# A change to a kernel

A Trainium2 kernel in raw Bass. Each change is traced through the code before it is run; then its result is given, and at the end why.

## The inputs

From the reference program:

~~~python
kernel_name = 'mk_adaln_d1_jaxref_r8_f7d8bc'
~~~

The reference program's inputs, by name, type and shape:

~~~text
L0_attn_x: float32 [16, 512, 128]
L0_attn_Win: float32 [128, 256]
L0_attn_bin_: float32 [256]
L0_attn_Bp: float32 [256, 16]
L0_attn_Cp: float32 [16, 256]
L0_attn_Dp: float32 [256]
L0_attn_Wout: float32 [256, 128]
L0_attn_bout: float32 [128]
L0_ffn_Wr: float32 [128, 8]
L0_ffn_br: float32 [8]
L0_ffn_W1: float32 [8, 128, 512]
L0_ffn_b1: float32 [8, 512]
L0_ffn_g1: float32 [8, 512]
L0_ffn_be1: float32 [8, 512]
L0_ffn_W2: float32 [8, 512, 128]
L0_ffn_b2: float32 [8, 128]
L0_ffn_g2: float32 [8, 128]
L0_ffn_be2: float32 [8, 128]
L0_c: float32 [16, 128]
L0_wmod: float32 [128, 768]
~~~

## The kernel

This version passes the check below. Parts that the changes do not touch are left out, as marked.

~~~python
from contextlib import ExitStack
import concourse.bass as bass
from concourse import mybir
def adaln_ssm_moe_kernel(nc, x_in, win_in, bin_in, bp_in, cp_in, dp_in, wout_in, bout_in, wr_in, br_in,
                         w1_in, b1_in, g1_in, be1_in, w2_in, b2_in, g2_in, be2_in, c_in, wmod_in, out):
    F32, F32R, BF16 = mybir.dt.float32, mybir.dt.float32r, mybir.dt.bfloat16
    I32, U32 = mybir.dt.int32, mybir.dt.uint32
    ALU = mybir.AluOpType
    ACT = mybir.ActivationFunctionType
    AX = mybir.AxisListType.X
    B, L, D = x_in.shape
    P = 128
    J = L // P
    T = B * L
    NT = T // P
    DI, NS = bp_in.shape
    CI = DI // P
    E, _, F = w1_in.shape
    CF = F // P
    TOPK = 2
    EPS = 1e-5
    DECAY = 0.9
    REGION = T + P
    EXPERT_TILES = TOPK * NT + E - 1
    SPARE = E * REGION
    NSPARE = EXPERT_TILES - TOPK * NT
    ROW = D + 2
    NOWHERE = 65536.0
    ROUND1_BATCHES = 4
    GROUP_ENDS = (ROUND1_BATCHES, 7, 10, 13, 14, 15, 16)
    ROUND1 = (ROUND1_BATCHES * J * TOPK * P - E * (P - 1)) // P
    ROUND2 = EXPERT_TILES - ROUND1
    assert ROUND1 % 8 == 0 and GROUP_ENDS[-1] == B and max(ROUND1, ROUND2) <= P
    assert D == P and B % 8 == 0 and E * CF == 4 * J * TOPK
    x_v = x_in.rearrange("b l d -> (b l) d").rearrange("(n p) d -> p n d", p=P)
    out_v = out.rearrange("b l d -> (b l) d").rearrange("(n p) d -> p n d", p=P)
    rows_d = nc.dram_tensor("expert_rows", (SPARE + NSPARE * P, ROW), F32, kind="Internal").ap()
    results_d = nc.dram_tensor("expert_results", (TOPK * T, D), F32, kind="Internal").ap()
    results_v = results_d.rearrange("(n p k) d -> p n (k d)", p=P, k=TOPK)
# ... lines 40 to 42 left out
    with ExitStack() as ctx:
        def sb(name, shape, dt=F32):
            return ctx.enter_context(nc.sbuf_tensor(name, shape, dt))
        def sem(name):
            return ctx.enter_context(nc.semaphore(name))
        bank = [ctx.enter_context(nc.psum_tensor(f"bank{n}", [P, 512], F32)) for n in range(8)]
        X = sb("X", [P, NT, D])
        W1hi = sb("W1hi", [P, E, F], F32R)
        W1lo = sb("W1lo", [P, E, F], F32R)
        W2 = sb("W2", [P, E * CF, D])
        SLOTS = 8
        shifts = sb("shifts", [P, SLOTS, 3 * D])
        shifts_flat = shifts[:].rearrange("p n d -> p (n d)")
        gb_rows = sb("gb_rows", [P, B, D])
        win = sb("win", [P, DI])
# ... lines 58 to 64 stand in the diff
        dcol = sb("dcol", [P, CI])
        boutc = sb("boutc", [P, 1])
# ... lines 67 to 92 left out
        b1hi = sb("b1hi", [E, F], F32R)
        b1_parts = sb("b1_parts", [P, E, F], F32R)
# ... lines 95 to 101 stand in the diff
        eps = sb("eps", [P, 1])
        root_of_eps = sb("root_of_eps", [P, 1])
# ... lines 104 to 107 left out
        token = sb("token", [P, NT])
        padding = sb("padding", [P, ROW])
# ... lines 110 to 117 left out
        assert L == F
# ... lines 119 to 126 left out
        nm = [sb(f"nm_{q}", [P, 2 * J]) for q in range(2)]
        ve12, sq12, hv12, rs12, nm12 = [sb(f"{name}_12", [P, 2, J]) for name in ("ve", "sq", "hv", "rs", "nm")]
        n2 = [sb(f"n2_{q}", [P, J, D]) for q in range(2)]
        h2T = [sb(f"h2T_{q}", [P, L]) for q in range(2)]
        RING = 5
        rows_ring = sb("rows_ring", [P, RING, J, ROW])
        rows = [rows_ring[:, k, :, :] for k in range(RING)]
        logit = [sb(f"logit_{q}", [P, J, E]) for q in range(2)]
        best = sb("best", [P, NT, 8])
        besti = [sb(f"besti_{q}", [P, J, 8], U32) for q in range(2)]
        hot = [sb(f"hot_{q}", [P, J, TOPK, E]) for q in range(2)]
        hots = [sb(f"hots_{q}", [P, J + 1, E], BF16) for q in range(2)]
        region = sb("region", [P, E], BF16)
        placed = [sb(f"placed_{q}", [P, J, TOPK, E]) for q in range(2)]
        slot = [sb(f"slot_{k}", [P, J, TOPK], I32) for k in range(RING)]
        GROUPS = len(GROUP_ENDS)
        EE = GROUPS * E
        cnt = sb("cnt", [P, EE])
        cnt_i = sb("cnt_i", [P, GROUPS, E], I32)
        nt_i = sb("nt_i", [P, EE], I32)
        nt_f = sb("nt_f", [P, EE])
        ends = sb("ends", [P, EE])
        ones_e = sb("ones_e", [P, EE])
        jump = sb("jump", [P, EE])
        step_of = sb("step_of", [P, EE])
        begin_row = sb("begin_row", [P, EE + 1])
        W1E = 2
        w1_raw = [shifts_flat[:, q * W1E * F:(q + 1) * W1E * F].rearrange("p (e f) -> p e f", e=W1E) for q in range(2)]
# ... lines 155 to 158 left out
        past = sb("past", [P, EE])
        hop = sb("hop", [P, EE])
        full = sb("full", [P, E + EE])
        own_turn = sb("own_turn", [P, 1])
        spread = sb("spread", [P, 2, P])
        tile_e = sb("tile_e", [P, EXPERT_TILES])
        experts = sb("experts", [P, EXPERT_TILES], I32)
        tile_row = sb("tile_row", [P, EXPERT_TILES], I32)
        hrow = [sb(f"hrow_{n}", [P, ROW])[:] for n in range(SLOTS)]
# ... lines 168 to 170 left out
        rT = h2T
# ... lines 172 to 180 left out
        vs = [wmod[:, (2 + n) * D:(3 + n) * D] for n in range(4)] + [sb(f"vs_{n}", [P, D])[:] for n in range(4, VS)]
        second_gains = [t[0:E, :] for t in vs[VS - 2:]]
# ... lines 183 to 189 stand in the diff
        EARLY = EXPERT_TILES // 8 + 1 - EARLY_TURN
        FIRST_COMBINED = 50
# ... lines 192 to 202 left out
        def tiles_for(b):
            return GROUP_ENDS[[b < end for end in GROUP_ENDS].index(True)] * J * TOPK + E - 1
# ... lines 205 to 243 left out
        small_loaded = sem("small_loaded")
# ... lines 245 to 255 left out
        gb_stored, gb_loaded, b1_stored = sem("gb_stored"), sem("gb_loaded"), sem("b1_stored")
        (n1_ready, t1_done, h1T_ready, xi0_done, xi1_done, xi0_ready, xi1_ready, z_done,
# ... lines 258 to 267 stand in the diff
        newton = [[sem(f"{what}{n}_ready") for what in ("sq", "hv", "rs")] for n in range(2)]
        cube_ready = sem("cube_ready")
        stats_ready, first_stats_ready, first_mv_ready = sem("stats_ready"), sem("first_stats_ready"), sem("first_mv_ready")
        rows_stored = [sem(f"rows_stored{k}") for k in range(RING)]
        sums_done, sums_copied, sums_stored, sums_loaded, w2_ready = (
            sem("sums_done"), sem("sums_copied"), sem("sums_stored"), sem("sums_loaded"), sem("w2_ready"))
        count_done, counts_ready, table_step, spread_ready, spread_done, table_ready, padding_stored = (
            sem("count_done"), sem("counts_ready"), sem("table_step"), sem("spread_ready"), sem("spread_done"),
            sem("table_ready"), sem("padding_stored"))
        hrow_loaded = [sem(f"hrow_loaded{n}") for n in range(SLOTS)]
        (t3_done, h3hi_ready, h3lo_ready, h_done, r_ready, tr_done, rT_ready, y_done, stf_ready, v0_ready, v_ready, sty_ready,
         vg_ready, vs_ready, y_ready, target_ready) = [sem(n) for n in (
             "t3_done", "h3hi_ready", "h3lo_ready", "h_done", "r_ready", "tr_done", "rT_ready", "y_done", "stf_ready", "v0_ready",
             "v_ready", "sty_ready", "vg_ready", "vs_ready", "y_ready", "target_ready")]
# ... lines 282 to 310 left out
        def run(step, first):
            for s in range(first, LAST1 + 1):
                step(s, s % 2, s // 2, s % RING)
# ... lines 314 to 318 left out
        def tiles(b):
            return bass.ds(b * J, J)
        @block.sync
        def _(sp):
# ... lines 323 to 326 left out
            sp.dma_start(win[:], win_in).then_inc(small_loaded, 16)
            sp.dma_start(wout[:], wout_in.rearrange("(c p) d -> p c d", p=P)).then_inc(small_loaded, 16)
            sp.dma_start(bp[:], bp_in.rearrange("(c p) s -> p c s", p=P)).then_inc(small_loaded, 16)
            sp.dma_start(cp[:], cp_in).then_inc(small_loaded, 16)
# ... lines 331 to 337 stand in the diff
            sp.dma_start(be1r[:], be1_in.rearrange("e (c p) -> (e c) p", p=P)).then_inc(gains_loaded, 16)
# ... lines 339 to 364 left out
            sp.dma_start(means[:, 0:E, :], sums_d[1:2].broadcast_to([P, E, D])).then_inc(sums_loaded, 16)
# ... lines 366 to 368 left out
            sp.dma_start(b1_parts[0:1, :, :].bitcast(F32), b1hi[:].bitcast(F32)).then_inc(b1_stored, 16)
            sp.dma_start(b1_parts[1:2, :, :].bitcast(F32), b1lo[:].bitcast(F32)).then_inc(b1_stored, 16)
            sp.wait_ge(dve_setup, SETUP_PADDING)
            for n in range(NSPARE):
                sp.dma_start(rows_d[SPARE + n * P:SPARE + (n + 1) * P, :], padding[:]).then_inc(spare_stored, 16)
# ... lines 374 to 382 left out
            row_of, expert_of = {}, {}
# ... lines 384 to 397 left out
            for k in range(RING):
                sp.wait_ge(rows_stored[k], stored(ROUND1_BATCHES, k))
            def load_rows(i, n):
                sp.dma_start(hrow[n], rows_d[bass.ds(row_of[i], P), :]).then_inc(hrow_loaded[n], 16)
            SHIFT_LAG = SLOTS // 2
            def load_shifts(i):
# ... lines 404 to 411 left out
                sp.dma_start(shift_rows[ring(i)], shifts_d[bass.ds(expert_of[i], 1), :].broadcast_to([P, 3 * D])).then_inc(shifts_loaded[shift_lane(i)], 16)
            def load_next(i):
                if i % AT_ONCE == 0:
                    load_row_numbers(i)
                sp.wait_ge(t3_done, i + 1 - SLOTS)
                sp.wait_ge(target_ready, i + 1 - SLOTS)
# ... lines 418 to 424 left out
            def store_padding(e):
# ... lines 426 to 431 left out
                sp.dma_start(rows_d[bass.ds(count_of[e] + e * REGION, P), :], padding[:]).then_inc(padding_stored, 16)
# ... lines 433 to 440 left out
            for k in range(RING):
                sp.wait_ge(rows_stored[k], stored(B, k))
# ... lines 443 to 446 left out
            def load_early(b):
# ... lines 448 to 451 left out
                sp.dma_start(early01[b % 2], results_v[:, tiles(b), :]).then_inc(early_loaded[b % 2], 16)
            def store_early(b):
                sp.wait_ge(early_out_ready, (b + 1) * J)
                sp.dma_start(out_v[:, tiles(b), :], X[:, tiles(b), :]).then_inc(out_stored, 16)
# ... lines 456 to 476 left out
            def load_late(b):
                results_of(tiles_for(b))
                sp.dma_start(late01[b], results_v[:, tiles(b), :]).then_inc(late_loaded[b], 16)
# ... lines 480 to 492 left out
            def store_late(b):
                sp.wait_ge(late_out_ready, b - EARLY + 1)
                sp.dma_start(out_v[:, tiles(b), :], X[:, tiles(b), :]).then_inc(out_stored, 16)
# ... lines 496 to 506 left out
        def _(pool):
            nc.gpsimd.iota(offs[:], pattern=[[1, P]], base=0, channel_multiplier=-1).then_inc(pool_consts, 1)
            nc.gpsimd.iota(iota_ei[:], pattern=[[1, E]], base=0, channel_multiplier=0).then_inc(pool_consts, 1)
            nc.gpsimd.iota(token_i[:], pattern=[[TOPK * P, NT]], base=0, channel_multiplier=TOPK).then_inc(pool_consts, 1)
# ... lines 511 to 514 left out
            for n in range(E // W1E):
                part = slice(n * W1E, (n + 1) * W1E)
                pool.wait_ge(w1_loaded[n % 2], n // 2 * 16 + 16)
                PIECES = 4
                width = F // PIECES
                for m in range(PIECES):
                    cut = slice(m * width, (m + 1) * width)
                    nc.gpsimd.tensor_copy(W1hi[:, part, cut], w1_raw[n % 2][:, :, cut]).then_inc(w1hi_ready, 1)
                for m in range(PIECES):
                    cut = slice(m * width, (m + 1) * width)
                    pool.wait_ge(w1hi_ready, n * PIECES + m + 1)
                    ins = nc.gpsimd.tensor_tensor(W1lo[:, part, cut], w1_raw[n % 2][:, :, cut], W1hi[:, part, cut], ALU.subtract)
                ins.then_inc(w1lo_ready, 1)
            def rows_of(b):
                pool.wait_ge(rows_ready, b + 1)
                pool.wait_ge(ids_ready, b + 1)
                pool.wait_ge(slot_ready, b + 1)
                pool.nop(nofuse=True)
            def store_rows(q, n):
                nc.gpsimd.indirect_dma_start(
                    out=rows_d, out_offset=bass.IndirectOffsetOnAxis(ap=slot[q][:, n // TOPK, n % TOPK:n % TOPK + 1], axis=0),
                    in_=rows[q][:, n // TOPK, :], in_offset=None).then_inc(rows_stored[q], 16)
            def store_batch(b, q):
                rows_of(b)
                for n in range(J * TOPK):
                    store_rows(q, n)
            def add_shift(i):
# ... lines 542 to 546 left out
            def store_results(i):
                k = ring(i)
                pool.wait_ge(target_ready, i + 1)
# ... lines 550 to 554 left out
                nc.gpsimd.indirect_dma_start(
                    out=results_d, out_offset=bass.IndirectOffsetOnAxis(ap=target[i % TARGETS][:], axis=0),
                    in_=y[k], in_offset=None, bounds_check=TOPK * T - 1, oob_is_err=False,
# ... lines 558 to 597 left out
        def _(act):
            act.wait_ge(c_loaded, 16)
            nc.scalar.activation(c_act[:], c_sb[:], ACT.Silu).then_inc(act_setup, 1)
            act.wait_ge(dve_setup, SETUP_PADDING)
            for e in range(E):
                ins = nc.scalar.activation(b1_parts[:, e, :], padding[:, 0:1].broadcast_to([P, F]), ACT.Copy)
            ins.then_inc(b1_zeroed, 1)
            def split_b1():
                act.wait_ge(gains_loaded, 48)
                act.wait_ge(dve_setup, SETUP_PADDING)
                nc.scalar.activation(b1hi[:], b1f[:], ACT.Copy).then_inc(act_setup, 1)
                nc.scalar.activation(onesr[:], onesf[:], ACT.Copy).then_inc(act_setup, 1)
# ... lines 610 to 615 left out
            def mixer_step(s, q, e, k):
# ... lines 617 to 621 left out
                if on(s - 2, B):
                    act.wait_ge(t2_done, s - 1)
                    nc.scalar.activation(h2T[q][:], bank[6][:], ACT.Identity, bias=mod[:, 3, bass.ds(s - 2, 1)],
                                         scale=mod[:, 4, bass.ds(s - 2, 1)]).then_inc(h2T_ready, 1)
# ... lines 626 to 640 left out
                if on(s - 2, B):
                    act.wait_ge(back_done, s - 1)
# ... lines 643 to 650 stand in the diff
                                         scale=mod[:, 2, bass.ds(s, 1)]).then_inc(mix_ready, 1)
                if on(s - 1, B):
                    normalise(s - 1, n2[1 - q], 0, rs[q], nm[q], range(J // 2, J)).then_inc(n2_ready, 1)
# ... lines 654 to 660 left out
            def early_y0g(b, j):
# ... lines 662 to 667 left out
                nc.scalar.activation(y0g[b % 2][:, j, :], early01[b % 2][:, j, 0:D], ACT.Copy,
# ... lines 669 to 676 left out
            def expert_step(s, n):
                q = n % 2
                if on(s + 1, EXPERT_TILES):
                    act.wait_ge(t3_done, s + 2)
                    nc.scalar.activation(h3hi[1 - q][:], bank[7 - q][:, 0:P], ACT.Copy).then_inc(h3hi_ready, 1)
# ... lines 682 to 691 left out
                if on(s - 1, EXPERT_TILES):
                    act.wait_ge(tr_done, s)
                    nc.scalar.activation(rT[1 - q][:], bank[3 * q][:], ACT.Copy).then_inc(rT_ready, 1)
                if on(s - 6, EXPERT_TILES) and not direct(s - 6):
# ... lines 696 to 699 left out
                    nc.scalar.activation(vs[(s - 6) % VS], vg[q][:], ACT.Copy, scale=rse[q][:, 1:2]).then_inc(vs_ready, 1)
# ... lines 701 to 711 left out
            def write_late(b):
                act.wait_ge(late_total_done, b - EARLY + 1)
                nc.scalar.activation(X[:, tiles(b), :], late_total[b], ACT.Copy).then_inc(late_out_ready, 1)
# ... lines 715 to 724 left out
        def _(dve):
            vec = nc.vector
            done = [0]
            def mark(ins):
                ins.then_inc(dve_setup, 1)
                done[0] += 1
            dve.wait_ge(pool_consts, 5)
            vec.tensor_scalar(ident[:], offs[:], 0.0, None, ALU.is_equal)
# ... lines 733 to 735 left out
            vec.tensor_copy(token[:], token_i[:])
            vec.tensor_scalar(own_tile[:], offs[:, 0:1], -1.0, None, ALU.mult)
            vec.memset(begin_row[:, EE:EE + 1], float(SPARE))
            vec.memset(hots[0][:, J, :], 0.0)
            vec.tensor_scalar(region[0:P // 2, :], iota_ei[0:P // 2, :], float(REGION // P - 1), None, ALU.mult)
            vec.tensor_scalar(region[P // 2:P, :], iota_ei[P // 2:P, :], float(REGION // P + 1), None, ALU.mult)
            vec.memset(onesf[:], 1.0)
            vec.memset(ones_e[:], 1.0)
            vec.memset(eps[:], EPS)
            mark(vec.memset(padding[:], 0.0))
            dve.wait_ge(dve_setup, 1)
            mark(vec.memset(padding[:, D:D + 1], NOWHERE))
            assert done[0] == SETUP_PADDING
            dve.wait_ge(pe_setup, 1)
            mark(vec.tensor_copy(cT[:], bank[0][:, 0:B]))
            assert done[0] == SETUP_CT
            def first_mods():
# ... lines 753 to 757 left out
                mark(vec.tensor_scalar(mod[:, 4, :], m[:, 4, :], 1.0, None, ALU.add))
                assert done[0] == SETUP_MOD
                vec.tensor_scalar(mod_sign[:], m[:, 2, :], 0.0, 2.0, ALU.is_ge, ALU.mult)
                mark(vec.tensor_scalar(gb_sign[:], bank[4][0:B, D:2 * D], 0.0, 2.0, ALU.is_ge, ALU.mult))
                dve.wait_ge(dve_setup, 5)
                vec.tensor_scalar(mod_sign[:], mod_sign[:], -1.0, None, ALU.add)
                mark(vec.tensor_scalar(gb_sign[:], gb_sign[:], -1.0, None, ALU.add))
                dve.wait_ge(dve_setup, 6)
                vec.tensor_tensor(mod_abs[:], mod_sign[:], m[:, 2, :], ALU.mult)
                mark(vec.tensor_tensor(gb_abs[:], gb_sign[:], bank[4][0:B, D:2 * D], ALU.mult))
                dve.wait_ge(dve_setup, 7)
                vec.scalar_tensor_tensor(mod[:, 2, :], mod_abs[:], 0.25, mod_sign[:], ALU.max, ALU.mult)
                mark(vec.scalar_tensor_tensor(gb_raw[:], gb_abs[:], 0.25, gb_sign[:], ALU.max, ALU.mult))
                assert done[0] == SETUP_GB
            def gains_setup():
                dve.wait_ge(pe_setup, 4)
                vec.tensor_copy(g1T[:], bank[7][:, 0:E * CF])
                vec.tensor_scalar(be1_g1m[:, :, 1], bank[7][:, 0:E * CF], 1.0 / F, None, ALU.mult)
                mark(vec.tensor_copy(be1_g1m[:, :, 0], bank[7][:, E * CF:2 * E * CF]))
                assert done[0] == SETUP_SUMS
                dve.wait_ge(act_setup, 2)
                mark(vec.tensor_tensor(b1lo[:], b1f[:], b1hi[:], ALU.subtract))
# ... lines 780 to 782 left out
                dve.wait_ge(table_step, ticks[0])
            def table_step_done(ins):
                ins.then_inc(table_step, 1)
                ticks[0] += 1
            def ends_of(parts):
                table_step_done(vec.tensor_tensor_scan(ends[:, 0:parts], ones_e[:, 0:parts], nt_f[:, 0:parts], 0.0, ALU.mult, ALU.add))
            def passed(parts):
                vec.tensor_scalar(past[:, 0:parts], ends[:, 0:parts], own_tile[:], None, ALU.is_le)
                table_step_done(vec.scalar_tensor_tensor(hop[:, 0:parts], ends[:, 0:parts], own_tile[:], jump[:, 0:parts], ALU.is_le, ALU.mult))
            def own_sums(parts):
                vec.tensor_reduce(own_e[:], past[:, 0:parts], axis=AX, op=ALU.add)
                table_step_done(vec.tensor_reduce(own_hop[:], hop[:, 0:parts], axis=AX, op=ALU.add))
            def own_first_row():
                table_step_done(vec.scalar_tensor_tensor(own_row[:], own_tile[:], float(P), own_hop[:], ALU.mult, ALU.add))
            def spread_out():
                vec.tensor_scalar(spread[:, 0, :], ident[:], own_e[:], None, ALU.mult)
                ins = vec.tensor_scalar(spread[:, 1, :], ident[:], own_row[:], None, ALU.mult)
                ins.then_inc(spread_ready, 1)
            def round1_table(s, m):
# ... lines 802 to 808 left out
                if n == 0:
                    table_step_done(vec.tensor_scalar(nt_i[:, 0:E], cnt_i[:, 0, :], P.bit_length() - 1, None, ALU.logical_shift_right))
# ... lines 811 to 829 left out
            def round2_table(n):
# ... lines 831 to 845 left out
                if n == 5:
                    vec.tensor_tensor(nt_f[:], full[:, E:E + EE], full[:, 0:EE], ALU.subtract)
                    table_step_done(vec.scalar_tensor_tensor(
                        begin_row[:, 0:EE].rearrange("p (g e) -> p g e", e=E), full[:, 0:EE].rearrange("p (g e) -> p g e", e=E), float(P),
                        base_e[:].rearrange("p (o e) -> p o e", o=1).broadcast_to([P, GROUPS, E]), ALU.mult, ALU.add))
                if n == 6:
                    table_step_done(vec.tensor_tensor(step_of[:], begin_row[:, 1:EE + 1], begin_row[:, 0:EE], ALU.subtract))
                if n == 7:
                    ends_of(EE)
                    table_step_done(vec.scalar_tensor_tensor(jump[:], nt_f[:], -float(P), step_of[:], ALU.mult, ALU.add))
                if n == 8:
                    passed(EE)
                if n == 9:
                    own_sums(EE)
                if n == 10:
                    vec.tensor_reduce(own_turn[:], past[:, E - 1:EE - E:E], axis=AX, op=ALU.add)
                    own_first_row()
                if n == 11:
                    vec.tensor_tensor(own_row[:], own_row[:], begin_row[:, 0:1], ALU.add)
                    table_step_done(vec.scalar_tensor_tensor(own_e[:], own_turn[:], -float(E), own_e[:], ALU.mult, ALU.add))
# ... lines 866 to 872 stand in the diff
            def first_stats(b, j):
# ... lines 874 to 888 left out
            def table_link(ins):
                table_step_done(ins)
# ... lines 891 to 907 left out
            def scale_w2(s, m):
                n = (s - W2_FROM) * W2_PIECES + m
                if 0 <= n < E * CF:
                    if n == 0:
                        dve.wait_ge(sums_loaded, 16)
                    ins = vec.scalar_tensor_tensor(W2[:, n:n + 1, :], W2[:, n:n + 1, :], g1T[:, n:n + 1],
# ... lines 914 to 922 left out
            def mixer_step(s, q, e, k):
                p = 1 - q
                both = slice(0 if on(s - 1, B) else J, 2 * J if on(s + 2, B) else J)
# ... lines 926 to 928 left out
                k3 = (k - 3) % RING
# ... lines 930 to 937 left out
                    copy_sums(0)
# ... lines 939 to 948 stand in the diff
                    dve.wait_ge(logit_ready, c + 1)
                    dve.nop(nofuse=True)
                    for j in range(J):
                        ins = vec.max(best[:, c * J + j, :], logit[p][:, j, :])
                    ins.then_inc(best_ready, 1)
                scale_w2(s, 1)
                round1_table(s, 1)
                if on(c, B):
                    dve.wait_ge(best_ready, c + 1)
                    dve.nop(nofuse=True)
                    for j in range(J):
                        ins = vec.max_index(besti[p][:, j, :], best[:, c * J + j, :], logit[p][:, j, :])
# ... lines 961 to 963 left out
                if on(c, B):
                    dve.wait_ge(besti_ready, c + 1)
                    vec.tensor_tensor(
                        hot[p][:], iota_e[:].rearrange("p (a b e) -> p a b e", a=1, b=1).broadcast_to([P, J, TOPK, E]),
                        besti[p][:, :, 0:TOPK].rearrange("p j (k o) -> p j k o", o=1).broadcast_to([P, J, TOPK, E]),
                        ALU.is_equal).then_inc(hot_ready, 1)
                    if on(c - RING, B):
                        dve.wait_ge(rows_stored[k3], stored(c, k3))
                    vec.tensor_copy(rows[k3][:, :, D], token[:, tiles(c)])
                    dve.wait_ge(hot_ready, c + 1)
                    vec.tensor_tensor(hots[p][:, 0:J, :], hot[p][:, :, 0, :], hot[p][:, :, 1, :], ALU.add).then_inc(hots_ready, 1)
                if on(a, B):
                    xa = X[:, tiles(a), :]
                    dve.wait_ge(mix_done, s)
                    vec.tensor_tensor(xa, xa, bank[5][:].rearrange("p (j d) -> p j d", j=J), ALU.add).then_inc(x1_ready, 1)
                if on(c, B):
                    vec.tensor_copy(rows[k3][:, :, D + 1], besti[p][:, :, 0]).then_inc(ids_ready, 1)
                if on(a, B):
                    dve.wait_ge(x1_ready, s)
                    dve.nop(nofuse=True)
                    for j in range(J):
# ... lines 985 to 1026 left out
                if any_norm:
# ... lines 1028 to 1030 left out
                    if on(s - 3, B):
                        dve.wait_ge(n2_ready, s - 2)
# ... lines 1033 to 1040 left out
                if on(c, B):
                    dve.wait_ge(rank_done, c + 1)
                    if c in GROUP_ENDS[:-1]:
                        vec.tensor_copy(cnt_i[:, GROUP_ENDS.index(c), :], bank[7][:, COUNTS])
# ... lines 1045 to 1051 stand in the diff
                    first_mv(s + 3)
                refine(0)
# ... lines 1054 to 1058 left out
                if on(c, B):
                    dve.wait_ge(placed_ready, c + 1)
                    with nc.allow_low_precision(reason="one whole number below 2**24 and zeros"):
                        vec.tensor_reduce(slot[k3][:], placed[p][:], axis=AX, op=ALU.add).then_inc(slot_ready, 1)
# ... lines 1063 to 1074 left out
            dve.wait_ge(small_loaded, 16 * 9)
# ... lines 1076 to 1079 left out
            mark(vec.tensor_reduce(ccol[:], cpT[:], axis=AX, op=ALU.add))
            dve.wait_ge(dve_setup, SETUP_GB + 2)
            vec.tensor_scalar(fcol[:], dcol[:], -DECAY, None, ALU.mult)
            mark(vec.tensor_tensor(ecol[:], ccol[:], dcol[:], ALU.add))
# ... lines 1084 to 1087 left out
            mark(ins)
# ... lines 1089 to 1093 left out
            dve.wait_ge(best_ready, B)
            vec.tensor_tensor(lead[:], best[:, :, 0], best[:, :, 1], ALU.subtract).then_inc(lead_ready, 1)
            dve.wait_ge(table_ready, 1)
            def target_of(i, n):
                dve.wait_ge(hrow_loaded[n], (i + SLOTS - n) * (16 // SLOTS))
                if i >= TARGETS:
                    dve.wait_ge(results_stored[pair(i - TARGETS)], 16 * pair_uses(i - TARGETS))
                vec.tensor_scalar(target[i % TARGETS][:], hrow[n][:, D + 1:D + 2], tile_e[:, i:i + 1],
                                  hrow[n][:, D:D + 1], ALU.not_equal, ALU.add).then_inc(target_ready, 1)
            def last_y(i, p):
                k = ring(i)
                dve.wait_ge(vg_ready, i + 1)
                dve.wait_ge(rse_ready, i + 4)
                if last_user(i) is not None:
# ... lines 1108 to 1110 left out
            def expert_step(s, n):
                q, p = n % 2, 1 - n % 2
                if s == TABLE2_STEPS + 1:
                    dve.wait_ge(spread_done, 2)
# ... lines 1115 to 1117 left out
                if on(s - 3, EXPERT_TILES):
                    k3 = ring(s - 3)
# ... lines 1120 to 1122 left out
                    vec.scalar_tensor_tensor(wide(v0[p]), wide(bank[4 + p][:, 0:D]), rse[q][:, 0:1],
                                             wide(shift_rows[k3][:, 0:D]), ALU.mult, ALU.add).then_inc(v0_ready, 1)
# ... lines 1125 to 1172 left out
            def early_sum(b, j):
# ... lines 1174 to 1176 left out
                ins = vec.scalar_tensor_tensor(ysum[b % 2][:, j, :], early01[b % 2][:, j, D:2 * D],
                                               gate[:, 1, b * J + j:b * J + j + 1], y0g[b % 2][:, j, :], ALU.mult, ALU.add)
                ins.then_inc(early_sum_ready, 1)
            def late_sum(b, groups):
                for j in groups:
# ... lines 1182 to 1186 left out
                    ins = vec.scalar_tensor_tensor(ysum[b % 2][:, j, :], late01[b][:, j, D:2 * D],
# ... lines 1188 to 1208 left out
            for h in range(2):
# ... lines 1210 to 1213 left out
                vec.tensor_tensor(late_gb[LAST][:, part, :], ysum[LAST % 2][:, part, :],
                                  gb_rows[:, LAST:B, :].broadcast_to([P, HALF, D]), ALU.mult).then_inc(last_gb_ready, 1)
# ... lines 1216 to 1218 left out
        def _(pe):
            mm, tr = nc.tensor.matmul, nc.tensor.transpose
            pe.wait_ge(dve_setup, SETUP_PADDING)
            pe.wait_ge(act_setup, 1)
            tr(bank[0][:, 0:B], c_act[:], ident[0:B, 0:B]).then_inc(pe_setup, 1)
# ... lines 1224 to 1231 left out
            mm(bank[4][0:B, D:2 * D], cT[:], wmod[:, 5 * D:6 * D], start=True, stop=True).then_inc(pe_setup, 1)
            keep_busy(3)
            pe.wait_ge(small_loaded, 16 * 9)
# ... lines 1235 to 1238 left out
            def gains():
                pe.wait_ge(gains_loaded, 48)
                tr(bank[7][:, 0:E * CF], g1r[:], ident[0:E * CF, 0:E * CF])
                tr(bank[7][:, E * CF:2 * E * CF], be1r[:], ident[0:E * CF, 0:E * CF]).then_inc(pe_setup, 1)
# ... lines 1243 to 1253 left out
            def transpose_batch(to, of):
                for j in range(J):
                    ins = tr(bank[to][:, j * P:(j + 1) * P], of(j), ident[:])
                return ins
            def mixer_step(s, q, e, k):
                p = 1 - q
                if on(s, B):
                    pe.wait_ge(h1T_ready, s + 1)
                    mm(bank[1][:], win[:, 0:P], h1T[q][:], start=True, stop=True).then_inc(xi0_done, 1)
                    mm(bank[2][:], win[:, P:2 * P], h1T[q][:], start=True, stop=True).then_inc(xi1_done, 1)
# ... lines 1264 to 1266 left out
                if on(s - 2, B):
                    pe.wait_ge(n2_ready, s - 1)
                    if on(s - 3, B):
# ... lines 1270 to 1283 stand in the diff
                        mm(acc[:, j + 1:J, :], ones[:], hots[p][:, j:j + 1, :].broadcast_to([P, J - 1 - j, E]),
                           start=False, stop=False)
                    if on(s - 4, B):
                        pe.wait_ge(carry_ready, s - 3)
                    mm(acc, ones[:], hots[p][:, J:J + 1, :].broadcast_to([P, J, E]),
# ... lines 1289 to 1291 left out
                if on(s, B):
                    pe.wait_ge(xi0_ready, s + 1)
                    mm(bank[3][:], wz[:, 0, :], xi[q][:, 0, :], start=True, stop=False)
                    pe.wait_ge(xi1_ready, s + 1)
                    mm(bank[3][:], wz[:, 1, :], xi[q][:, 1, :], start=False, stop=False)
                    mm(bank[3][:, 1:L], wv[:, 0, :], xi[q][:, 0, 0:L - 1], start=False, stop=False)
                    mm(bank[3][:, 1:L], wv[:, 1, :], xi[q][:, 1, 0:L - 1], start=False, stop=True).then_inc(z_done, 1)
# ... lines 1299 to 1301 left out
                if on(s - 2, B):
                    pe.wait_ge(h2T_ready, s - 1)
# ... lines 1304 to 1312 stand in the diff
                if on(s - SUMS_FROM, E):
                    sums_of(s - SUMS_FROM)
            run(mixer_step, FIRST1)
            pe.wait_ge(carry_ready, B)
            pe.wait_ge(x1_ready, B)
            mm(bank[5][:, 0:E], ones[:], hots[B % 2][:, J, :], start=True, stop=True).then_inc(count_done, 1)
            pe.wait_ge(placed_ready, B)
            pe.wait_ge(rows_ready, B)
# ... lines 1321 to 1325 left out
            def load_expert(i):
                _, values = nc.values_load_multi_w_load_instructions(
                    experts[0:1, i:i + 1], engines=(mybir.EngineType.PE,), min_val=0, max_val=E - 1,
                    skip_runtime_bounds_check_because="a count of experts, cut off at E - 1")
                expert_of[i] = values[0]
            def expert_step(s, n):
                q, p = n % 2, 1 - n % 2
                if on(s + 1, EXPERT_TILES):
                    row_slot = (n + 1) % SLOTS
                    pe.wait_ge(hrow_loaded[row_slot], (s + 1 + SLOTS - row_slot) * (16 // SLOTS))
                    tr(bank[6 + p][:, 0:P], hrow[row_slot][:, 0:D], ident[:]).then_inc(t3_done, 1)
                if on(s, EXPERT_TILES):
                    e = expert_of[s]
                    h = bank[1 + q][:].rearrange("p (o f) -> p o f", o=1)
                    pe.wait_ge(h3lo_ready, s + 1)
                    if on(s - 2, EXPERT_TILES):
                        pe.wait_ge(r_ready, s - 1)
                    mm(h, onesr[:], b1_parts[:, bass.ds(e, 1), :], start=True, stop=False)
                    mm(h, h3hi[q][:], W1hi[:, bass.ds(e, 1), :], start=False, stop=False)
                    mm(h, h3hi[q][:], W1lo[:, bass.ds(e, 1), :], start=False, stop=False)
                    mm(h, h3lo[q][:], W1hi[:, bass.ds(e, 1), :], start=False, stop=True).then_inc(h_done, 1)
                if on(s + 1, EXPERT_TILES):
                    load_expert(s + 1)
                if on(s - 1, EXPERT_TILES):
                    pe.wait_ge(r_ready, s)
                    for ch in range(CF):
                        ins = tr(bank[3 * q][:, ch * P:(ch + 1) * P], r[p][:, ch * P:(ch + 1) * P], ident[:])
                    ins.then_inc(tr_done, 1)
                if on(s - 2, EXPERT_TILES):
                    e2 = expert_of[s - 2]
                    acc = bank[4 + q][:, 0:D].rearrange("p (o d) -> p o d", o=1)
                    pe.wait_ge(rT_ready, s - 1)
                    if on(s - 4, EXPERT_TILES):
# ... lines 1359 to 1365 stand in the diff
                    ins.then_inc(y_done, 1)
# ... lines 1367 to 1371 left out
            for b in range(EARLY, LAST):
                mm(late_total[b], ident[:], X[:, tiles(b), :], start=True, stop=False)
            for b in range(EARLY, LAST):
                pe.wait_ge(late_gb_ready, b - EARLY + 1)
                mm(late_total[b], ident[:], late_gb[b], start=False, stop=True).then_inc(late_total_done, 1)
# ... lines 1377 to 1395 left out
~~~

## The check

Each version is built for the chip and then run in the instruction-level simulator with its race detector on. The run must end, and the outputs must be finite and agree with the reference within bounds. A version can fail by a data race, a semaphore race, a deadlock, NaN or inf, wrong values, a read of memory that it has not written, or a refusal by the build. The simulator fills memory that was never written with NaN and refuses most reads of bytes that still belong to an earlier tile.

## Change 1, to the kernel above

~~~diff
--- before.py
+++ after.py
@@ -58,7 +58,6 @@
         wout = sb("wout", [P, CI, D])
         wz = sb("wz", [P, CI, D])
         wv = sb("wv", [P, CI, D])
-        wr = sb("wr", [P, E])
         br = sb("br", [P, E])
         wmod = sb("wmod", [P, 6 * D])
         bcol = sb("bcol", [P, CI])
@@ -95,7 +94,9 @@
         onesr = sb("onesr", [P, P], F32R)
         onesf = sb("onesf", [P, P])
         offs = sb("offs", [P, P], I32)
-        ident = sb("ident", [P, P])
+        WIDE = P + E
+        ident_wr = sb("ident_wr", [P, WIDE])
+        ident, wr = ident_wr[:, 0:P], ident_wr[:, P:WIDE]
         before = sb("before", [P, P], BF16)
         ones = sb("ones", [P, P], BF16)
         decay = sb("decay", [P, L])
@@ -183,7 +184,11 @@
         TARGETS = 32
         target = [sb(f"target_{n}", [P, 1], I32) for n in range(TARGETS)]
         gate = sb("gate", [P, TOPK, NT])
-        COUNTS = slice(2 * J * E, 2 * J * E + E)
+        ACC = slice(WIDE, WIDE + J * E)
+        COUNTS = slice(WIDE + J * E, WIDE + J * E + E)
+        TABLE = WIDE + J * E + E
+        back = bank[6][:, 0:(J - 1) * WIDE].rearrange("p (j c) -> p j c", c=WIDE)
+        back_last = bank[7][:, 0:WIDE].rearrange("p (j c) -> p j c", c=WIDE)
         y0g = n1
         ysum = n2
         EARLY_TURN = 6
@@ -258,10 +263,10 @@
          scan_ready, mix_ready, mix_done) = [sem(n) for n in (
              "n1_ready", "t1_done", "h1T_ready", "xi0_done", "xi1_done", "xi0_ready", "xi1_ready", "z_done",
              "scan_ready", "mix_ready", "mix_done")]
-        (x1_ready, n2_ready, t2_done, h2T_ready, back_done, logit_done, rows_ready, logit_ready, best_ready,
+        (x1_ready, n2_ready, t2_done, h2T_ready, back_done, rows_ready, logit_ready, best_ready,
          besti_ready, hot_ready, hots_ready, carry_ready, rank_done, placed_ready, slot_ready,
          ids_ready) = [sem(n) for n in (
-             "x1_ready", "n2_ready", "t2_done", "h2T_ready", "back_done", "logit_done", "rows_ready", "logit_ready",
+             "x1_ready", "n2_ready", "t2_done", "h2T_ready", "back_done", "rows_ready", "logit_ready",
              "best_ready", "besti_ready", "hot_ready", "hots_ready", "carry_ready", "rank_done",
              "placed_ready", "slot_ready", "ids_ready")]
         mv_ready, ve_ready, guess_ready, nm_ready = [sem(n) for n in ("mv_ready", "ve_ready", "guess_ready", "nm_ready")]
@@ -331,7 +336,7 @@
             sp.dma_start(bcol[:], bin_in.rearrange("(c p) -> p c", p=P), allow_slow_non_contiguous=True).then_inc(small_loaded, 16)
             sp.dma_start(dcol[:], dp_in.rearrange("(c p) -> p c", p=P), allow_slow_non_contiguous=True).then_inc(small_loaded, 16)
             sp.dma_start(boutc[:], bout_in.rearrange("(p o) -> p o", o=1), allow_slow_non_contiguous=True).then_inc(small_loaded, 16)
-            sp.dma_start(wr[:], wr_in).then_inc(small_loaded, 16)
+            sp.dma_start(wr, wr_in).then_inc(small_loaded, 16)
             sp.dma_start(br[:], br_in.rearrange("(o e) -> o e", o=1).broadcast_to([P, E])).then_inc(small_loaded, 16)
             sp.dma_start(X[:, J:NX, :], x_v[:, J:NX, :]).then_inc(x_loaded[0], 16)
             sp.dma_start(g1r[:], g1_in.rearrange("e (c p) -> (e c) p", p=P)).then_inc(gains_loaded, 16)
@@ -643,8 +648,8 @@
                     k2 = (k - 2) % RING
                     if on(s - 2 - RING, B):
                         act.wait_ge(rows_stored[k2], stored(s - 2, k2))
-                    nc.scalar.activation(rows[k2][:, :, 0:D], bank[6][:].rearrange("p (j d) -> p j d", j=J),
-                                         ACT.Copy).then_inc(rows_ready, 1)
+                    nc.scalar.activation(rows[k2][:, 0:J - 1, 0:D], back[:, :, 0:D], ACT.Copy)
+                    nc.scalar.activation(rows[k2][:, J - 1:J, 0:D], back_last[:, :, 0:D], ACT.Copy).then_inc(rows_ready, 1)
                 if on(s, B):
                     act.wait_ge(scan_ready, s + 1)
                     nc.scalar.activation(mixT[q][:], scan[q][:], ACT.Identity, bias=ga_bout[:, bass.ds(s, 1)],
@@ -866,7 +871,7 @@
                 if n == 12:
                     spread_out()
             def write_table(of, begin, end):
-                tile_of, row_of = of[:, P:P + end - begin], of[:, 2 * P:2 * P + end - begin]
+                tile_of, row_of = of[:, TABLE:TABLE + end - begin], of[:, TABLE + P:TABLE + P + end - begin]
                 vec.tensor_copy(tile_e[:, begin:end], tile_of)
                 vec.tensor_scalar(experts[:, begin:end], tile_of, float(E - 1), None, ALU.min)
                 vec.tensor_scalar(tile_row[:, begin:end], row_of, 0.0, float(SPARE + (NSPARE - 1) * P), ALU.max, ALU.min).then_inc(table_ready, 1)
@@ -939,10 +944,11 @@
                 if s == SUMS_FROM + E:
                     copy_sums(1)
                 if on(c, B):
-                    dve.wait_ge(logit_done, c + 1)
-                    vec.tensor_tensor(logit[p][:], bank[7][:, 0:J * E].rearrange("p (j e) -> p j e", j=J),
-                                      br[:].rearrange("p (o e) -> p o e", o=1).broadcast_to([P, J, E]),
-                                      ALU.add).then_inc(logit_ready, 1)
+                    dve.wait_ge(back_done, c + 1)
+                    vec.tensor_tensor(logit[p][:, 0:J - 1, :], back[:, :, D:WIDE],
+                                      br[:].rearrange("p (o e) -> p o e", o=1).broadcast_to([P, J - 1, E]), ALU.add)
+                    vec.tensor_tensor(logit[p][:, J - 1:J, :], back_last[:, :, D:WIDE],
+                                      br[:].rearrange("p (o e) -> p o e", o=1), ALU.add).then_inc(logit_ready, 1)
                 scale_w2(s, 0)
                 round1_table(s, 0)
                 if on(c, B):
@@ -1045,7 +1051,7 @@
                     if c == TABLE1_WRITTEN:
                         write_table(bank[7], 0, ROUND1)
                     vec.tensor_tensor(placed[p][:], hot[p][:],
-                                      bank[7][:, J * E:2 * J * E].rearrange("p (j o e) -> p j o e", j=J, o=1)
+                                      bank[7][:, ACC].rearrange("p (j o e) -> p j o e", j=J, o=1)
                                       .broadcast_to([P, J, TOPK, E]), ALU.mult).then_inc(placed_ready, 1)
                 cube()
                 if following:
@@ -1270,14 +1276,14 @@
                         pe.wait_ge(rows_ready, s - 2)
                     transpose_batch(6, lambda j: n2[q][:, j, :]).then_inc(t2_done, 1)
                 if on(s - 3, B):
-                    acc = bank[7][:, J * E:2 * J * E].rearrange("p (j e) -> p j e", j=J)
+                    acc = bank[7][:, ACC].rearrange("p (j e) -> p j e", j=J)
                     pe.wait_ge(hots_ready, s - 2)
                     if isinstance(s, int) and s - 3 in GROUP_ENDS[:-1]:
                         pe.wait_ge(carry_ready, s - 3)
                         mm(bank[7][:, COUNTS], ones[:], hots[p][:, J, :], start=True, stop=True)
                     if isinstance(s, int) and s - 3 == TABLE1_WRITTEN:
                         pe.wait_ge(spread_ready, 1)
-                        mm(bank[7][:, P:3 * P], onesf[:], spread[:].rearrange("p t i -> p (t i)"), start=True, stop=True).then_inc(spread_done, 1)
+                        mm(bank[7][:, TABLE:TABLE + 2 * P], onesf[:], spread[:].rearrange("p t i -> p (t i)"), start=True, stop=True).then_inc(spread_done, 1)
                     mm(acc, before[:], hots[p][:, 0:J, :], start=True, stop=False)
                     mm(acc, ones[:], region[:].rearrange("p (o e) -> p o e", o=1).broadcast_to([P, J, E]), start=False, stop=False)
                     for j in range(J - 1):
@@ -1304,9 +1310,9 @@
                     if on(s - 3, B):
                         pe.wait_ge(placed_ready, s - 2)
                     for j in range(J):
-                        ins = mm(bank[7][:, j * E:(j + 1) * E], h2T[q][:, j * P:(j + 1) * P], wr[:], start=True, stop=True)
-                    ins.then_inc(logit_done, 1)
-                    transpose_batch(6, lambda j: h2T[q][:, j * P:(j + 1) * P]).then_inc(back_done, 1)
+                        ins = mm(back[:, j, :] if j < J - 1 else back_last[:, 0, :], h2T[q][:, j * P:(j + 1) * P], ident_wr[:],
+                                 start=True, stop=True)
+                    ins.then_inc(back_done, 1)
                 if isinstance(s, int) and s == -1:
                     gains()
                     keep_busy(3)
@@ -1359,7 +1365,7 @@
                         pe.wait_ge(v0_ready, s - 3)
                     if s == TABLE2_STEPS:
                         pe.wait_ge(spread_ready, 2)
-                        mm(bank[5][:, P:3 * P], onesf[:], spread[:].rearrange("p t i -> p (t i)"), start=True, stop=True).then_inc(spread_done, 1)
+                        mm(bank[5][:, TABLE:TABLE + 2 * P], onesf[:], spread[:].rearrange("p t i -> p (t i)"), start=True, stop=True).then_inc(spread_done, 1)
                     for ch in range(CF):
                         ins = mm(acc, rT[q][:, ch * P:(ch + 1) * P], W2[:, bass.ds(e2 * CF + ch, 1), :],
                                  start=(ch == 0), stop=(ch == CF - 1))
~~~

### Trace

1. Hunks in order.
 - `wr` loses its own buffer. `ident_wr` [P, WIDE] now holds the identity in 0:P and `wr` in P:WIDE.
 - `ACC`, `COUNTS`, `TABLE`, `back` (bank 6) and `back_last` (bank 7) are defined.
 - The semaphore `logit_done` goes away.
 - The `wr` DMA targets the new view.
 - ACT copies `rows` in two parts, from banks 6 and 7.
 - `write_table` reads at `TABLE`.
 - DVE adds `br` to logits from banks 6 and 7 after `back_done`.
 - The `placed` read moves to `ACC`.
 - The PE `acc`, counts and table matmuls move columns.
 - The logit matmuls and back-transposes merge into J matmuls with `ident_wr` as moving operand.
 - The round 2 table in bank 5 moves to `TABLE`.

2. Sizes. `bank[5]` of 512 columns splits as (j d) with d=128, so J=4 and L=512. With F=L, CF=4; `E * CF == 4 * J * TOPK` gives 32, so E=8. WIDE=136. `back` takes 3*136=408 columns of bank 6. `back_last` takes 0:136 of bank 7, `ACC` 136:168, `COUNTS` 168:176, the table 176:432. All fit in 512 fp32 and nothing overlaps. In bank 5, `TABLE` 176:432 also fits; the accumulator there uses 0:128. SBUF use is unchanged, 136+0 against 128+8 columns.

3. Are the operands legal? `ident` and `wr` are now access patterns, and `ident[:]`, `ident[0:B, 0:B]` slice them as `hrow[n][:, D:D + 1]` slices another. The moving operand has 136 columns, under 512, and its output stays inside one bank. ACT and DVE may read fp32 PSUM, and each DVE add has just one PSUM input. In `back_last` the view is [P,1,136]; its slices [P,1,128] and [P,1,8] match `rows[k2][:, J-1:J, 0:D]` and `logit[p][:, J-1:J, :]`.

4. Is `ident_wr` whole before its first use as moving operand? DVE writes 0:P in setup and PE waits on `dve_setup`. The `wr` DMA still increments `small_loaded`, and PE prints `pe.wait_ge(small_loaded, 16 * 9)` before the mixer. The two writers touch disjoint columns. This is ordered.

5. Values. `h2T` slice as stationary times `[ident | wr]` gives h2 rows in 0:128 and logits in 128:136, as the two former instructions did. Each matmul has `start=True`, which clears bits of a bank but not data. The three in bank 6 accumulate nothing. In bank 7 the `acc` group of batch s-3 is issued before `back_last` of batch s-2, so no open group loses its bits. The counts matmul comes before `acc` starts, and its data survives.

6. Bank 7 reuse. PE at step s writes `back_last` for batch s-2. Earlier readers include ACT's `rows` copy of batch s-3, covered by `pe.wait_ge(rows_ready, s - 2)`; DVE's logit add of s-3, which precedes `hots_ready` on DVE through `best_ready`, and PE waits `hots_ready, s - 2`; and `placed`, covered by `placed_ready, s - 2`. The `acc` write in the same bank also comes after `hots_ready`. Those edges hold.

7. Bank 6 reuse. Its old reader was ACT alone, so `rows_ready` was enough. The new reader is DVE: `logit[p][:, 0:J - 1, :]` from `back[:, :, D:WIDE]`. What makes PE wait for that read before overwriting bank 6? The next writer is `transpose_batch(6, lambda j: n2[q][:, j, :])` at PE step s, covering all 512 columns.

8. Which DVE step reads? PE uses `hots_ready, s - 2` for batch s-3, and `k3 = (k - 3) % RING` serves batch c, so c=s-3. At s=3, DVE reads batch 0 after `back_done >= 1`. That increment came from PE step 2.
 PE step 3 issues the xi matmuls after `h1T_ready >= 4`, then waits `n2_ready >= 2` and `rows_ready >= 1`, then transposes batch 1 into bank 6. Only after this does it wait `hots_ready >= 1`, the first printed wait that implies the logit add is done.

9. Does `n2_ready >= 2` imply it indirectly? ACT increments it in step 2 by `normalise(s - 1, n2[1 - q], ..., rs[q], nm[q], ...)` for batch 1, with statistics of x1 of batch 1, made in DVE step 2 (`x1_ready, s` belongs to a=s-1). DVE's logit add of batch 0 stands in DVE step 3, later on that queue. `rows_ready >= 1` is ACT step 2 and waits on `back_done`, not on DVE's logit add. Neither closes it.
 PE lines 1264 to 1266 are not printed; the batch-s input chain (`h1T_ready, s + 1`) is made a step ahead, as is the n2 chain.

10. A middle trip, s=9: PE waits `n2_ready >= 8`, `rows_ready >= 7` and overwrites bank 6 with batch 7, while DVE step 9 may not yet have read the logits of batch 6. The removed pairing kept the logits in bank 7, rewritten only after `hots_ready` and `placed_ready`. At the last, s=B+1=17, PE transposes batch 15 while DVE reads batch 14, with the same gap.

11. A second new pair: ACT's copy of `back[:, :, 0:D]` and DVE's read of `back[:, :, D:WIDE]` both start from `back_done` of the same batch. The columns differ, but the Trainium skill's PSUM page says ScalarE and VectorE reads of one bank and quadrant at the same time collide, disjoint columns included. No printed wait orders these two; whether a left-out DVE wait does cannot be seen.

12. Remaining places. Table 1: `write_table(bank[7], ...)` reads inside 176:432 before `placed_ready`, and `back_last` ends at 136, so it is intact. Removing `logit_done` leaves no printed waiter. No cycle appears, since `back_done` needs no later DVE work than before.

13. Weighing. Layout, arithmetic and bank 7 hold. Bank 6 gained a DVE reader, and the next n2 transposes into it are held by `n2_ready` and `rows_ready`, neither of which follows from that read. The gap recurs in every full mixer step, first at s=3, so a detector that works from ordering should report it before values are compared. The residual doubt is PE lines 1264 to 1266. The forecast is a data race on bank 6, with the ACT and DVE pair in the same bank as a second form.

Verdict before the run: it fails with a data race (chance of passing: 17 in 100).

### Result

The version failed with a data race.

~~~text
PsumBankConflict: PSUM bank conflict (core 0): Activation READ(bank6) and the earlier DVE READ(bank6) both use PSUM bank 6, partitions 0-31, and nothing orders them: the earlier instruction is DVE instruction #153 and engine Activation is only synchronized with DVE instructions through #151.
Prior Instruction I-7105 : DVE TensorTensor wait:S[back_done]>=1 out=[dt.float32@logit_0_set:[[32, 128], [1, 24]]] in=[dt.float32@bank6_set+128:[[512, 128], [136, 3], [1, 8]], dt.float32@br_set:[[8, 128], [0, 3], [1, 8]]] op=AluOpType.add 
Current Instruction I-4595 : ACT Activation wait:S[back_done]>=1 out=[dt.float32@rows_ring_set:[[2600, 128], [130, 3], [1, 128]]] in=[dt.float32@bank6_set:[[512, 128], [136, 3], [1, 128]], 0, 1, 0] func=ActivationFunctionType.Copy 
~~~

## Trying a fix

Step 11 found it: ACT's `rows` copy (I-4595) and DVE #153's logit add (I-7105) read bank 6 on `back_done` >= 1, while ACT knows DVE only through #151. Both banks need ACT before DVE; steps 7 to 10's overwrite needs PE to wait for `logit_ready`.

~~~diff
--- before.py
+++ after.py
@@ -945,5 +945,5 @@
                     copy_sums(1)
                 if on(c, B):
-                    dve.wait_ge(back_done, c + 1)
+                    dve.wait_ge(rows_ready, c + 1)
                     vec.tensor_tensor(logit[p][:, 0:J - 1, :], back[:, :, D:WIDE],
                                       br[:].rearrange("p (o e) -> p o e", o=1).broadcast_to([P, J - 1, E]), ALU.add)
@@ -1274,5 +1274,5 @@
                     pe.wait_ge(n2_ready, s - 1)
                     if on(s - 3, B):
-                        pe.wait_ge(rows_ready, s - 2)
+                        pe.wait_ge(logit_ready, s - 2)
                     transpose_batch(6, lambda j: n2[q][:, j, :]).then_inc(t2_done, 1)
                 if on(s - 3, B):
~~~

`rows_ready` follows both ACT reads, so the DVE adds start after them in banks 6 and 7. PE's next transposes then follow both readers through `logit_ready`. ACT's copy belongs to an earlier step, and PE already needed `hots_ready` from the same DVE step, so a deadlock is unlikely. The risk left is a wait in a left-out DVE line before the add, or another unseen bank 7 user. Chance of passing: 85 in 100.

The patched version passed the check.

The simulator found no race or deadlock in the patched version, which was not run on a chip. The patch cures the fault. It gives up the overlap of `rows` copy and logit add, and of that add and the next transposes. "Both banks need ACT before DVE" is too strong: either order parts the readers. The `logit_ready` hunk was not tested alone, so its need is not proven.

## Why change 1 failed

The rule that decides is per bank and quadrant, reads against reads included. It comes from the PSUM page, and the message applies it.

Before the change the banks differed: ACT read bank 6 after `back_done`, and DVE read logits in bank 7 after `logit_done`.

A chip would be harmed if the reads overlap, which a shared trigger makes likely: the page gives `PSUM_COLLISION`, status 1004 and wrong data for colliding readers. Not run.

The trace in hindsight. The forecast was right, but the trace put another pair first. Step 11 names the reported one. Step 13 is false in its ranking: it calls that pair "a second form" and leads with the transposes "first at s=3"; the message reports the two reads at `back_done` 1, batch 0. Step 13 is also false where it says that bank 7 holds. ACT's copy and DVE's add both read `back_last` there, again from `back_done` alone, and nothing orders that pair either. The `rows_ready` wait orders the pairs in both banks.

By the printed waits alone, the overwrite of steps 7 to 10 is open. No run shows it, and a wait in the unprinted PE lines 1264 to 1266 could close it. The patched version closes it with `pe.wait_ge(logit_ready, s - 2)`. The result settles step 11's doubt: no left-out DVE wait orders the pair.

To carry over. When a change makes two engines read results in the same quadrant of one PSUM bank, check that the readers are ordered with each other, since disjoint columns and read-only access do not prevent a bank collision.
